# A change to a kernel

A Trainium2 kernel in Tile for eight cores. Each change is traced through the code before it is run; then its result is given, and at the end why.

## The inputs

From the reference program:

~~~python
kernel_name = 'mk_hybrid_d1_jaxref_r8_6378d1'
~~~

The reference program's inputs, by name, type and shape, before any split over the cores:

~~~text
L0_attn_a_x: bfloat16 [2, 1024, 512]
L0_attn_a_bv_q: bfloat16 [4, 128]
L0_attn_a_bv_k: bfloat16 [4, 128]
L0_attn_a_bv_v: bfloat16 [4, 128]
L0_attn_b_Wqkv: bfloat16 [512, 544]
L0_attn_b_Wo: bfloat16 [512, 512]
L0_ffn_weight: bfloat16 [512, 512]
L0_ffn_bias: bfloat16 [512]
L0_ffn_gate_w: bfloat16 [8, 512]
L0_ffn_in_channel_scale: bfloat16 [8, 512]
L0_ffn_out_channel_scale: bfloat16 [8, 512]
~~~

## The kernel

This version passes the check below.

~~~python
import numpy as np
import ml_dtypes
import concourse.bass as bass
from concourse import mybir
BF = mybir.dt.bfloat16
F32 = mybir.dt.float32
I32 = mybir.dt.int32
AF = mybir.ActivationFunctionType
OP = mybir.AluOpType
AX = mybir.AxisListType
EPS = 1e-5
NEG = -1e30
QLIM2 = 225.0
KLIM2 = 16.0
GROUPS = [list(range(8))]
def input_shard_spec():
    return {"L0_attn_a_x": ("core_a", None, None)}
def _tables():
    bf = ml_dtypes.bfloat16
    own = np.zeros((8, 128, 800), np.float32)
    for pid in range(8):
        j = pid % 4
        for ii in range(32):
            own[pid, 4 * ii + j, ii] = 1.0
        for r in range(32):
            for p in range(128):
                jj, ii = p // 32, p % 32
                if 4 * ii + jj > 4 * r + j:
                    for g in range(4):
                        own[pid, 32 * g + r, 32 + p] = NEG
                if p > 4 * r + j:
                    own[pid, r, 160 + p] = NEG
        kk = np.arange(512)
        kpos = 128 * (kk // 128) + 4 * (kk % 32) + (kk % 128) // 32
        qpos = 4 * np.arange(128) + j
        own[pid, :, 288:800] = np.where(kpos[None, :] > qpos[:, None], NEG, 0.0)
    com = np.zeros((128, 260 + 1024 + 2048 + 1024), np.float32)
    com[:, 0:128] = np.eye(128)
    rr = np.zeros((128, 4, 32))
    for p in range(128):
        rr[p, :, p % 32] = 1.0
    com[:, 128:256] = rr.reshape(128, 128)
    for p in range(128):
        if p % 32 < 16:
            com[p, 256 + p // 32] = 1.0
    kc = np.zeros((128, 8, 128))
    qc = np.zeros((128, 2, 8, 128))
    sm = np.zeros((128, 8, 128))
    slopes = np.array([2.0 ** (-0.25 * (h + 1)) for h in range(32)], np.float64).astype(np.float32)
    hi = slopes.astype(bf).astype(np.float32)
    lo = (slopes - hi).astype(bf).astype(np.float32)
    p = np.arange(128)
    klo = 4 * (p % 32) + p // 32
    for g in range(4):
        b = 32 * g + 16
        for kb in range(8):
            kc[b + 0, kb] = 128 * kb
            kc[b + 1, kb] = 128 * kb
            kc[b + 2, kb] = klo
            kc[b + 3, kb] = klo
            kc[b + 4, kb] = 1.0
            kc[b + 5, kb] = 1.0
        for m in range(8):
            h = 4 * m + g
            qc[b + 0, :, m] = hi[h]
            qc[b + 1, :, m] = lo[h]
            qc[b + 2, :, m] = hi[h]
            qc[b + 3, :, m] = lo[h]
            for hf in range(2):
                qc[b + 4, hf, m] = -slopes[h] * 4 * (128 * hf + np.arange(128))
            sm[h, m, b + 5] = 1.0
    com[:, 260:1284] = kc.reshape(128, 1024)
    com[:, 1284:3332] = qc.reshape(128, 2048)
    com[:, 3332:4356] = sm.reshape(128, 1024)
    return own.astype(bf), com.astype(bf)
def kernel(tc, ins, outs):
    nc = tc.nc
    own_np, com_np = _tables()
    own_d = nc.inline_tensor(own_np, name="own_tab")
    com_d = nc.inline_tensor(com_np, name="com_tab")
    idf_np = np.zeros((128, 130), np.float32)
    idf_np[:, 0:128] = np.eye(128)
    idf_np[:, 128] = (np.arange(128) % 32) < 16
    idf_np[:, 129] = 0.25 * idf_np[:, 128]
    idf_d = nc.inline_tensor(idf_np, name="idf_tab")
    x_in = ins["L0_attn_a_x"]
    with tc.sbuf_pool(name="sb", bufs=1) as sb, tc.sbuf_pool(name="wk", bufs=2) as wk, tc.sbuf_pool(
        name="pp", bufs=6
    ) as pp, tc.psum_pool(name="psc", bufs=2) as psc, tc.psum_pool(name="pav", bufs=2) as pav, tc.psum_pool(
        name="pgen", bufs=2
    ) as pgen:
        pidg = nc.gpsimd.partition_id()
        own = sb.tile([128, 800], BF, name="own")
        nc.gpsimd.dma_start(out=own[:], in_=own_d[bass.ds(pidg, 1)].squeeze(0))
        RG = {}
        x = sb.tile([128, 8, 512], BF, name="x")
        com = sb.tile([128, 4356], BF, name="com")
        xr = x_in[0].rearrange("(n p) d -> p n d", p=128)
        nc.sync.dma_start(out=x[:, 0:1], in_=xr[:, 0:1])
        nc.scalar.dma_start(out=x[:, 1:2], in_=xr[:, 1:2])
        nc.sync.dma_start(out=x[:, 2:4], in_=xr[:, 2:4])
        nc.scalar.dma_start(out=com[:, 0:260], in_=com_d[:, 0:260])
        idf = sb.tile([128, 130], F32, name="idf")
        bvr = sb.tile([4, 3, 128], BF, name="bvr")
        for i, k in enumerate("qkv"):
            nc.sync.dma_start(out=bvr[:, i], in_=ins["L0_attn_a_bv_" + k][:, :])
        nc.scalar.dma_start(out=idf[:], in_=idf_d[:, :])
        gwr = sb.tile([8, 512], BF, name="gwr")
        nc.sync.dma_start(out=gwr[:], in_=ins["L0_ffn_gate_w"][:, :])
        nc.sync.dma_start(out=x[:, 4:6], in_=xr[:, 4:6])
        nc.sync.dma_start(out=x[:, 6:8], in_=xr[:, 6:8])
        wraw = sb.tile([128, 4, 512], BF, name="wraw")
        nc.sync.dma_start(out=wraw[:], in_=ins["L0_ffn_weight"][:, :].rearrange("(n p) d -> p n d", p=128))
        wqr = sb.tile([128, 4, 544], BF, name="wqr")
        nc.sync.dma_start(out=wqr[:], in_=ins["L0_attn_b_Wqkv"][:, :].rearrange("(n p) d -> p n d", p=128))
        bir = sb.tile([4, 128], BF, name="bir")
        nc.sync.dma_start(out=bir[:], in_=ins["L0_ffn_bias"][:].rearrange("(b p) -> b p", b=4))
        ics = sb.tile([8, 512], BF, name="ics")
        nc.sync.dma_start(out=ics[:], in_=ins["L0_ffn_in_channel_scale"][:, :])
        ocs = sb.tile([8, 512], BF, name="ocs")
        nc.sync.dma_start(out=ocs[:], in_=ins["L0_ffn_out_channel_scale"][:, :])
        nc.sync.dma_start(out=com[:, 260:4356], in_=com_d[:, 260:4356])
        wo = sb.tile([128, 4, 512], BF, name="wo")
        nc.sync.dma_start(out=wo[:], in_=ins["L0_attn_b_Wo"][:, :].rearrange("(n p) c -> p n c", p=128))
        bib = sb.tile([128, 512], BF, name="bib")
        nc.sync.dma_start(out=bib[:], in_=ins["L0_ffn_bias"][:].partition_broadcast(128))
        ident = com[:, 0:128]
        RM = com[:, 128:256].rearrange("p (a b) -> p a b", a=4)
        gsel = com[:, 256:260]
        KC = com[:, 260:1284].rearrange("p (k c) -> p k c", k=8)
        QC = com[:, 1284:3332].rearrange("p (f m q) -> p f m q", f=2, m=8)
        SELM = com[0:32, 3332:4356].rearrange("p (m c) -> p m c", m=8)
        SEL = own[:, 0:32]
        LB = own[:, 32:160]
        LA = own[:, 160:288]
        MASKN = own[:, 288:800]
        nhalf = sb.tile([128, 8], F32, name="nhalf")
        nc.gpsimd.memset(nhalf[:], -0.5)
        onesb = sb.tile([128, 128], BF, name="onesb")
        nc.vector.memset(onesb[:], 1.0)
        ones512 = sb.tile([128, 128], BF, name="ones512")
        nc.vector.memset(ones512[:], 1.0 / 512.0)
        onesf = sb.tile([128, 1], F32, name="onesf")
        nc.vector.memset(onesf[:], 1.0)
        wqp = sb.tile([128, 4, 32, 32], BF, name="wqp")
        wkv = sb.tile([128, 4, 4, 32], BF, name="wkv")
        kvc = sb.tile([128, 4, 32], BF, name="kvc")
        rmask = idf[:, 128:129]
        kmask = idf[:, 129:130]
        VA = sb.tile([128, 8, 32], BF, name="VA")
        nc.gpsimd.memset(VA[:], 1.0)
        wz = sb.tile([128, 512], BF, name="wz")
        nc.vector.memset(wz[:], 0.0)
        scratch = pav.tile([128, 512], F32, name="scratch", tag="av")
        early = [True]
        tail = [False, 0]
        wn = [0]
        fm = [False]
        def warm(n, src):
            if n == 0:
                return
            to = scratch if early[0] else pav.tile([128, 512], F32, name="wt", tag="av") if tail[0] else gen([128, 512], name="wt")
            for _ in range(n):
                nc.tensor.matmul(to[:, 0 : src.shape[1]], lhsT=wz[:, 0:128], rhs=src, start=True, stop=True)
        def gen(shape, dt=F32, name="g"):
            tail[1] += 1
            if tail[0] and tail[1] % 2:
                return psc.tile(shape, dt, name=name, tag="sc")
            return pgen.tile(shape, dt, name=name, tag="gen")
        xn = sb.tile([128, 8, 512], BF, name="xn")
        kT = sb.tile([128, 4, 8, 128], BF, name="kT")
        qT = sb.tile([128, 4, 2, 128], BF, name="qT")
        xqT = sb.tile([128, 4, 2, 128], BF, name="xqT")
        ab = sb.tile([4, 3], F32, name="ab")
        bsg = sb.tile([4, 3, 128], F32, name="bsg")
        cT = sb.tile([128, 3, 4], F32, name="cT")
        tiny = sb.tile([4, 1], F32, name="tiny")
        nc.vector.memset(tiny[:], 1.2e-38)
        al4 = sb.tile([4, 3, 4], F32, name="al4")
        def binds():
            nc.scalar.activation(bsg[:], bvr[:], AF.Sign, bias=tiny[:])
            junk = sb.tile([4, 128], F32, name="junk")
            for i in range(3):
                nc.scalar.activation(junk[:], bvr[:, i], AF.Abs, scale=1.0 / 128.0, accum_out=ab[:, i : i + 1])
            for i in range(3):
                nc.gpsimd.tensor_scalar(al4[:, i], idf[0:4, 0:4], ab[:, i : i + 1], 0.0, op0=OP.mult, op1=OP.add)
            yield
            pt = gen([128, 3, 4])
            for i in range(3):
                nc.tensor.matmul(pt[:, i], lhsT=bsg[:, i], rhs=al4[:, i], start=True, stop=True)
            nc.vector.tensor_copy(cT[:], pt[:])
            nc.vector.tensor_tensor(cT[:, 0], cT[:, 0], cT[:, 1], op=OP.mult)
            nc.vector.tensor_scalar(cT[:, 2], cT[:, 2], 0.5, None, op0=OP.mult)
            yield
        SC = 4.0 * 128 ** (-0.5) / 2.0
        def ln0(hf):
            st = []
            for t2 in range(0, 4, 2):
                bs = wk.tile([128, 2, 6], F32, name="bs")
                mv = wk.tile([128, 2, 2], F32, name="mv")
                for t in range(2):
                    nc.vector.bn_stats(bs[:, t], x[:, 4 * hf + t2 + t])
                for t in range(2):
                    nc.vector.bn_aggr(mv[:, t], bs[:, t])
                ve = wk.tile([128, 2], F32, name="ve0")
                nc.vector.tensor_scalar(ve[:], mv[:, :, 1], EPS, None, op0=OP.add)
                r = wk.tile([128, 2], F32, name="r0")
                nc.gpsimd.tensor_tensor(r[:], ve[:], nhalf[:, 0:2], op=OP.pow)
                st.append((mv, r))
                yield
            for t2 in range(0, 4, 2):
                mv, r = st[t2 // 2]
                kb = 4 * hf + t2
                nm = wk.tile([128, 2], F32, name="nm0")
                nc.vector.scalar_tensor_tensor(nm[:], mv[:, :, 0], -1.0, r[:], op0=OP.mult, op1=OP.mult)
                for t in range(2):
                    nc.vector.tensor_scalar(xn[:, kb + t], x[:, kb + t], r[:, t : t + 1], nm[:, t : t + 1], op0=OP.mult, op1=OP.add)
                yield
                pk = psc.tile([128, 2, 4, 128], BF, name="pk", tag="sc")
                for t in range(2):
                    for h in range(4):
                        nc.tensor.transpose(pk[:, t, h], xn[:, kb + t, 128 * h : 128 * h + 128], ident)
                if hf == 0:
                    warm(2, xn[:, kb + 1])
                yield
                kv2 = kT[:, :, kb : kb + 2].rearrange("p h t c -> p t h c")
                nc.scalar.copy(kv2, pk[:])
                yield
        def attnA(hf, res):
            for h in range(4):
                eng, jj = nc.vector, RG["jv"]
                own_cols = kT[:, h, 4 * hf : 4 * hf + 4].rearrange("p t (i f) -> p t i f", f=4)[:, :, :, bass.ds(jj, 1)].squeeze(3)
                eng.tensor_scalar(
                    qT[:, h, hf].rearrange("p (t i) -> p t i", t=4), own_cols, cT[:, 0, h : h + 1], 0.0, op0=OP.mult, op1=OP.add
                )
            acc = pav.tile([128, 4, 128], F32, name="acc", tag="av")
            nkb = 4 * hf + 4
            first = [True]
            prev = None
            def sums(info, P):
                for z in range(2):
                    kb, q0, n = info[z]
                    for h in range(4):
                        vh = xn[:, kb, 128 * h : 128 * h + 128]
                        nc.tensor.matmul(acc[:, h, q0:128], lhsT=vh, rhs=onesb[:, 0:n], start=first[0], stop=False, skip_group_check=True)
                        first[0] = False
                        nc.tensor.matmul(acc[:, h, q0:128], lhsT=vh, rhs=P[:, z, h * n : h * n + n], start=False, stop=(kb == nkb - 1), skip_group_check=True)
            yield
            for kb2 in range(0, nkb, 2):
                ps = psc.tile([128, 2, 512], F32, name="psA", tag="sc")
                P = pp.tile([128, 2, 512], BF, name="PA", tag="P")
                info = []
                for z in range(2):
                    kb = kb2 + z
                    q0 = max(0, 32 * (kb - 4 * hf))
                    n = 128 - q0
                    diag = kb >= 4 * hf
                    pv = ps[:, z, 0 : 4 * n].rearrange("p (h q) -> p h q", h=4)
                    for h in range(4):
                        nc.tensor.matmul(pv[:, h], lhsT=kT[:, h, kb], rhs=qT[:, h, hf, q0:128], start=(h == 0), stop=False, skip_group_check=True)
                    if diag:
                        nc.tensor.matmul(pv[:, :, 0:32], lhsT=LA, rhs=RM, start=False, stop=True, skip_group_check=True)
                    info.append((kb, q0, n))
                if info[0][2] == info[1][2]:
                    nc.scalar.activation(P[:], ps[:], AF.Tanh, scale=SC)
                else:
                    for z in range(2):
                        w = 4 * info[z][2]
                        nc.scalar.activation(P[:, z, 0:w], ps[:, z, 0:w], AF.Tanh, scale=SC)
                if prev is not None:
                    sums(*prev)
                prev = (info, P)
                if kb2 == 0:
                    pr = gen([128, 4, 4, 32])
                    for t in range(4):
                        for h in range(4):
                            nc.tensor.matmul(pr[:, h, t], lhsT=x[:, 4 * hf + t, 128 * h : 128 * h + 128], rhs=SEL, start=(t == 0 and h == 0), stop=True, skip_group_check=True)
                    nc.scalar.copy(xqT[:, :, hf], pr[:].rearrange("p h t i -> p h (t i)"))
                yield
            sums(*prev)
            yield
            x1 = res
            for h in range(4):
                nc.vector.scalar_tensor_tensor(x1[:, h, hf], acc[:, h], cT[:, 2, h : h + 1], xqT[:, h, hf], op0=OP.mult, op1=OP.add)
            yield
        wbT = sb.tile([128, 4, 512], BF, name="wbT")
        gw1 = sb.tile([128, 4, 8], BF, name="gw1")
        biT = sb.tile([128, 4], F32, name="biT")
        wm = sb.tile([128, 544], BF, name="wm")
        def prep_gate():
            gs = sb.tile([8, 1], F32, name="gs")
            gwc = sb.tile([8, 512], BF, name="gwc")
            nc.scalar.activation(gwc[:], gwr[:], AF.Copy, scale=-1.0 / 512.0, accum_out=gs[:])
            nc.scalar.activation(gwc[:], gwr[:], AF.Identity, bias=gs[:])
            yield
            pg = gen([128, 5, 8], BF)
            for b in range(4):
                nc.tensor.transpose(pg[:, b], gwc[:, 128 * b : 128 * b + 128], ident[0:8, 0:8])
            nc.tensor.transpose(pg[:, 4, 0:4], bir[:], ident[0:4, 0:4])
            nc.vector.tensor_copy(gw1[:], pg[:, 0:4])
            nc.vector.tensor_copy(biT[:], pg[:, 4, 0:4])
            yield
        def prep_w():
            for hb in range(4):
                pw = gen([128, 4, 128], BF)
                for ob in range(4):
                    nc.tensor.transpose(pw[:, ob], wraw[:, ob, 128 * hb : 128 * hb + 128], ident)
                nc.scalar.activation(wbT[:, hb], pw[:].rearrange("p a b -> p (a b)"), AF.Sign)
                if hb % 2 == 1:
                    yield
        def win(t, c0):
            return bass.AP(t.tensor, t.offset + c0, [list(t.ap[0]), [16, 16], [1, 32]])
        def prep_qkv():
            pm = gen([128, 512])
            pm2 = gen([128, 32])
            for b in range(4):
                nc.tensor.matmul(pm2[:], lhsT=ones512[:], rhs=wqr[:, b, 512:544], start=(b == 0), stop=(b == 3))
            for b in range(4):
                nc.tensor.matmul(pm[:], lhsT=ones512[:], rhs=wqr[:, b, 0:512], start=(b == 0), stop=(b == 3))
            nc.scalar.copy(wm[:, 512:544], pm2[:])
            nc.scalar.copy(wm[:, 0:512], pm[:])
            yield
            nc.gpsimd.tensor_tensor(kvc[:], wqr[:, :, 512:544], wm[:, 512:544].unsqueeze(1).to_broadcast([128, 4, 32]), op=OP.subtract)
            nc.gpsimd.tensor_copy(wkv[:], kvc[:].unsqueeze(2).to_broadcast([128, 4, 4, 32]))
            yield
        def prep_win(eng, mh, b):
            eng.tensor_tensor(wqp[:, b, 16 * mh : 16 * mh + 16], win(wqr[:, b], 256 * mh), win(wm[:], 256 * mh), op=OP.subtract)
        def ffn1(x1, x2, wn):
            f2 = lambda t: t.rearrange("p b f q -> p b (f q)")
            pm = gen([128, 256], name="pm2")
            for b in range(4):
                nc.tensor.matmul(pm[:], lhsT=ones512[:], rhs=f2(x1[:])[:, b], start=(b == 0), stop=(b == 3))
            pms = wk.tile([128, 256], BF, name="pms2")
            nc.scalar.copy(pms[:], pm[:])
            ss, r = stats2(x1, lambda b: gw1[:, b], 8, wn)
            yield
            mx = wk.tile([128, 2], F32, name="mx2")
            nc.vector.reduce_max(mx[:], ss[:, :, 2:10], axis=AX.X)
            sd = wk.tile([128, 2, 8], F32, name="sd2")
            nc.vector.tensor_tensor(sd[:], ss[:, :, 2:10], mx[:].unsqueeze(2).to_broadcast([128, 2, 8]), op=OP.subtract)
            e = wk.tile([128, 2, 8], F32, name="e2")
            sm = wk.tile([128, 2], F32, name="sm2")
            for f in range(2):
                nc.scalar.activation(e[:, f], sd[:, f], AF.Exp, scale=r[:, f : f + 1], accum_out=sm[:, f : f + 1])
            xc = wk.tile([128, 4, 256], BF, name="xc2")
            nc.vector.tensor_tensor(xc[:], f2(x1[:]), pms[:].unsqueeze(1).to_broadcast([128, 4, 256]), op=OP.subtract)
            yield
            rc = wk.tile([128, 2], F32, name="rc2")
            nc.vector.reciprocal(rc[:], sm[:])
            rr = wk.tile([128, 2], F32, name="rr2")
            nc.vector.tensor_tensor(rr[:], rc[:], r[:], op=OP.mult)
            rt = wk.tile([128, 2, 2, 8], BF, name="rt2")
            nc.vector.tensor_tensor(rt[:, 0], e[:], rc[:].unsqueeze(2).to_broadcast([128, 2, 8]), op=OP.mult)
            nc.vector.tensor_tensor(rt[:, 1], e[:], rr[:].unsqueeze(2).to_broadcast([128, 2, 8]), op=OP.mult)
            prt = gen([8, 2, 2, 128], BF, name="prt2")
            for z in range(2):
                for f in range(2):
                    nc.tensor.transpose(prt[:, z, f], rt[:, z, f], ident)
            rT = wk.tile([8, 2, 256], BF, name="rT2")
            nc.vector.tensor_copy(rT[:], prt[:].rearrange("p z f q -> p z (f q)"))
            yield
            xpb = wk.tile([128, 4, 256], BF, name="xpb2")
            for b in range(4):
                nc.gpsimd.tensor_scalar(xpb[:, b], f2(x1[:])[:, b], 1.0, biT[:, b : b + 1], op0=OP.mult, op1=OP.add)
            hT = wk.tile([128, 4, 256], BF, name="hT2")
            for b2 in range(0, 4, 2):
                pi = gen([128, 2, 256], name="pi2")
                for b in range(2):
                    nc.tensor.matmul(pi[:, b], lhsT=ics[:, 128 * (b2 + b) : 128 * (b2 + b) + 128], rhs=rT[:, 0], start=True, stop=True)
                nc.vector.tensor_tensor(hT[:, b2 : b2 + 2], xc[:, b2 : b2 + 2], pi[:], op=OP.mult)
            po = psc.tile([128, 4, 256], F32, name="po2", tag="sc")
            for b in range(4):
                nc.tensor.matmul(po[:, b], lhsT=ocs[:, 128 * b : 128 * b + 128], rhs=rT[:, 1], start=True, stop=True)
            osc = wk.tile([128, 4, 256], F32, name="osc2")
            nc.scalar.copy(osc[:], po[:])
            yield
            t = wk.tile([128, 4, 256], BF, name="t2")
            for o2 in range(0, 4, 2):
                pmn = gen([128, 2, 256], name="pmn2")
                for b in range(4):
                    for ob in range(2):
                        nc.tensor.matmul(pmn[:, ob], lhsT=wbT[:, b, 128 * (o2 + ob) : 128 * (o2 + ob) + 128], rhs=hT[:, b], start=(b == 0 and ob == 0), stop=(b == 3), skip_group_check=True)
                nc.vector.tensor_tensor(t[:, o2 : o2 + 2], pmn[:], osc[:, o2 : o2 + 2], op=OP.mult)
            for o2 in range(0, 4, 2):
                nc.vector.tensor_tensor(f2(x2[:])[:, o2 : o2 + 2], t[:, o2 : o2 + 2], xpb[:, o2 : o2 + 2], op=OP.add)
            yield
        def stats2(xT, cols, n, wn):
            st = gen([128, 2, 18], name="st2")
            for f in range(2):
                for b in range(4):
                    nc.tensor.matmul(st[:, f, 0:1], lhsT=xT[:, b, f], rhs=ones512[:, 0:1], start=(b == 0 and f == 0), stop=(b == 3), skip_group_check=True)
                for b in range(4):
                    nc.tensor.matmul(st[:, f, 2 : 2 + n], lhsT=xT[:, b, f], rhs=cols(b), start=False, stop=(b == 3), skip_group_check=True)
            sq = wk.tile([128, 4, 2, 128], BF, name="sq2")
            for f in range(2):
                nc.vector.tensor_tensor(sq[:, :, f], xT[:, :, f], xT[:, :, f], op=OP.mult)
                for b in range(4):
                    nc.tensor.matmul(st[:, f, 1:2], lhsT=sq[:, b, f], rhs=ones512[:, 0:1], start=False, stop=(b == 3), skip_group_check=True)
            warm(wn, sq[:, 0:2].rearrange("p a b c -> p (a b c)"))
            ss = wk.tile([128, 2, 18], F32, name="ss2")
            nc.vector.tensor_copy(ss[:, :, 0 : 2 + n], st[:, :, 0 : 2 + n])
            nv = wk.tile([128, 2, 2], F32, name="nv2")
            nc.vector.tensor_tensor(nv[:, 0], ss[:, :, 0], ss[:, :, 0], op=OP.mult)
            nc.vector.scalar_tensor_tensor(nv[:, 1], ss[:, :, 1], EPS, nv[:, 0], op0=OP.add, op1=OP.subtract)
            r = wk.tile([128, 2], F32, name="r2")
            nc.gpsimd.tensor_tensor(r[:], nv[:, 1], nhalf[:, 0:2], op=OP.pow)
            return ss, r
        def ffn2(xT, sq, res, wn):
            evict = nc.scalar.copy if wn else nc.vector.tensor_copy
            pm = gen([128, 128], name="pm")
            for b in range(4):
                nc.tensor.matmul(pm[:], lhsT=ones512[:], rhs=xT[:, b], start=(b == 0), stop=(b == 3))
            st = gen([128, 10], name="st")
            for b in range(4):
                nc.tensor.matmul(st[:, 0:1], lhsT=xT[:, b], rhs=ones512[:, 0:1], start=(b == 0), stop=(b == 3))
            for b in range(4):
                nc.tensor.matmul(st[:, 2:10], lhsT=xT[:, b], rhs=gw1[:, b], start=(b == 0), stop=(b == 3))
            for b in range(4):
                nc.tensor.matmul(st[:, 1:2], lhsT=sq[:, b], rhs=ones512[:, 0:1], start=(b == 0), stop=(b == 3))
            pms = wk.tile([128, 128], F32, name="pms")
            evict(pms[:], pm[:])
            nv = wk.tile([128, 2], F32, name="nv")
            nc.vector.tensor_scalar(nv[:, 0:1], st[:, 0:1], st[:, 0:1], None, op0=OP.mult)
            nc.vector.scalar_tensor_tensor(nv[:, 1:2], st[:, 1:2], EPS, nv[:, 0:1], op0=OP.add, op1=OP.subtract)
            ss = wk.tile([128, 10], F32, name="ss")
            nc.vector.tensor_copy(ss[:], st[:])
            r = wk.tile([128, 1], F32, name="r")
            nc.gpsimd.tensor_tensor(r[:], nv[:, 1:2], nhalf[:, 0:1], op=OP.pow)
            mx = wk.tile([128, 1], F32, name="mx")
            nc.vector.reduce_max(mx[:], ss[:, 2:10], axis=AX.X)
            sd = wk.tile([128, 8], F32, name="sd")
            nc.vector.tensor_scalar(sd[:], ss[:, 2:10], mx[:], None, op0=OP.subtract)
            warm(wn, wz[:])
            xc = wk.tile([128, 4, 128], BF, name="xc")
            nc.vector.tensor_tensor(xc[:], xT[:], pms[:].unsqueeze(1).to_broadcast([128, 4, 128]), op=OP.subtract)
            yield
            e = wk.tile([128, 8], F32, name="e")
            sm = wk.tile([128, 2], F32, name="sm")
            nc.scalar.activation(e[:], sd[:], AF.Exp, scale=r[:], accum_out=sm[:, 0:1])
            nc.vector.reciprocal(sm[:, 1:2], sm[:, 0:1])
            rt = wk.tile([128, 2, 8], BF, name="rt")
            nc.vector.tensor_scalar(rt[:, 0], e[:], sm[:, 1:2], None, op0=OP.mult)
            nc.vector.tensor_scalar(rt[:, 1], e[:], sm[:, 1:2], r[:], op0=OP.mult, op1=OP.mult)
            yield
            prt = gen([8, 2, 128], BF, name="prt")
            for z in range(2):
                nc.tensor.transpose(prt[:, z], rt[:, z], ident)
            rT = wk.tile([8, 2, 128], BF, name="rT")
            nc.vector.tensor_copy(rT[:], prt[:])
            px = gen([128, 4, 128], BF, name="px")
            for b in range(4):
                nc.tensor.transpose(px[:, b], xT[:, b], ident)
            if wn:
                warm(1, wz[:])
            yield
            hT = wk.tile([128, 4, 128], BF, name="hT")
            pis = [gen([128, 2, 128], name="pi") for _ in range(2)]
            for b in range(4):
                nc.tensor.matmul(pis[b // 2][:, b % 2], lhsT=ics[:, 128 * b : 128 * b + 128], rhs=rT[:, 0], start=True, stop=True)
            xpb = wk.tile([128, 512], BF, name="xpb")
            nc.vector.tensor_tensor(xpb[:], px[:].rearrange("p a b -> p (a b)"), bib[:], op=OP.add)
            for b2 in range(2):
                nc.vector.tensor_tensor(hT[:, 2 * b2 : 2 * b2 + 2], xc[:, 2 * b2 : 2 * b2 + 2], pis[b2][:], op=OP.mult)
            po = gen([128, 512], name="po")
            nc.tensor.matmul(po[:], lhsT=rT[:, 1], rhs=ocs[:], start=True, stop=True)
            osc = wk.tile([128, 512], F32, name="osc")
            evict(osc[:], po[:])
            yield
            x4 = wk.tile([128, 512], BF, name="x4")
            t = wk.tile([128, 512], BF, name="t")
            for c in range(2):
                cs = slice(256 * c, 256 * c + 256)
                pmn = gen([128, 256], name="pmn")
                for b in range(4):
                    nc.tensor.matmul(pmn[:], lhsT=hT[:, b], rhs=wbT[:, b, cs], start=(b == 0), stop=(b == 3))
                nc.vector.tensor_tensor(t[:, cs], pmn[:], osc[:, cs], op=OP.mult)
                nc.vector.tensor_tensor(x4[:, cs], t[:, cs], xpb[:, cs], op=OP.add)
                if c == 0:
                    yield
            res.append(x4)
            yield
        QT = sb.tile([128, 2, 8, 128], BF, name="QT")
        KV = sb.tile([128, 258], BF, name="KV")
        EV = sb.tile([128, 8, 258], BF, name="EV")
        KU = sb.tile([128, 8, 128], BF, name="KU")
        KM = x[:].rearrange("p (g a) (k c) -> p g a k c", a=2, c=128)
        VT = sb.tile([32, 8, 128], BF, name="VT")
        vv = sb.tile([128, 2], F32, name="vv")
        vs = sb.tile([128, 2], F32, name="vs")
        flag = [sb.tile([1, 1], I32, name=f"flag{i}") for i in range(2)]
        def qkv(x2, wn):
            f2 = lambda t: t.rearrange("p b f q -> p b (f q)")
            pkv = gen([128, 256], name="pkv")
            for b in range(4):
                nc.tensor.matmul(pkv[:], lhsT=wkv[:, b].rearrange("p g c -> p (g c)"), rhs=f2(x2[:])[:, b], start=(b == 0), stop=(b == 3))
            pks = wk.tile([128, 256], F32, name="pks")
            nc.scalar.copy(pks[:], pkv[:])
            ss, r = stats2(x2, lambda b: kvc[:, b, 0:16], 16, wn)
            yield
            pqs = []
            for hf in range(2):
                pq = psc.tile([128, 8, 128], F32, name="pq", tag="sc")
                for m in range(8):
                    if m == 6 and hf == 0:
                        prb = gen([128, 2, 128], name="prb")
                        for f in range(2):
                            nc.tensor.matmul(prb[:, f], lhsT=r[:, f : f + 1].to_broadcast([128, 128]), rhs=idf[:, 0:128], start=True, stop=True)
                    for b in range(4):
                        w = wqp[:, b, 4 * m : 4 * m + 4].rearrange("p g c -> p (g c)")
                        nc.tensor.matmul(pq[:, m], lhsT=w, rhs=x2[:, b, hf], start=(b == 0), stop=(b == 3))
                pqs.append(pq)
            rb = wk.tile([128, 2, 2, 128], F32, name="rb")
            nc.scalar.copy(rb[:, 0], prb[:])
            nc.scalar.activation(rb[:, 1], prb[:], AF.Copy, scale=rmask)
            kn = wk.tile([128, 2, 16], F32, name="kn")
            nc.vector.scalar_tensor_tensor(kn[:], ss[:, :, 2:18], 0.25, r[:].unsqueeze(2).to_broadcast([128, 2, 16]), op0=OP.mult, op1=OP.mult)
            k2 = wk.tile([128, 2, 16], F32, name="k2")
            nc.vector.tensor_tensor(k2[:], kn[:], kn[:], op=OP.mult)
            ks = wk.tile([128, 2], F32, name="ks")
            nc.vector.reduce_sum(ks[:], k2[:], axis=AX.X)
            nc.vector.tensor_copy(KV[:, 256:258], ks[:])
            nc.vector.tensor_tensor(KV[:, 0:256], pks[:], rb[:, 0].rearrange("p f q -> p (f q)"), op=OP.mult)
            with tc.collective(replica_groups=GROUPS, shared_outs=[EV[:]], sems=1) as cc:
                (recv,) = cc.sems
                inc = cc.remote_dma_broadcast_einops(EV[:], KV[:], remote_sem=recv, repeat="R p f -> S p R f")
                cc.wait_inc(recv, inc, acquire=[EV[:]])
            yield
            q2s = [sb.tile([128, 8, 128], BF, name=f"q2{f}") for f in range(2)]
            q1 = sb.tile([128, 8, 128], F32, name="q1")
            def qt(hf):
                q2 = q2s[hf]
                pq = q1 if hf else pqs[0]
                for mh in range(2):
                    ms = slice(4 * mh, 4 * mh + 4)
                    nc.vector.tensor_tensor(QT[:, hf, ms], pq[:, ms], rb[:, 1, hf].unsqueeze(1).to_broadcast([128, 4, 128]), op=OP.mult)
                    if hf == 0:
                        nc.vector.tensor_tensor(QT[:, hf, ms], QT[:, hf, ms], QC[:, hf, ms], op=OP.add)
                        nc.scalar.activation(q2[:, ms], QT[:, hf, ms], AF.Square)
                        nc.scalar.copy(q1[:, ms], pqs[1][:, ms])
                if hf:
                    nc.vector.tensor_tensor(QT[:, hf], QT[:, hf], QC[:, hf], op=OP.add)
                    nc.vector.tensor_tensor(q2[:], QT[:, hf], QT[:, hf], op=OP.mult)
            def norms(hf):
                pn = gen([128, 8, 4], name="pn")
                for m in range(8):
                    nc.tensor.matmul(pn[:, m], lhsT=q2s[hf][:, m], rhs=gsel, start=(m == 0), stop=True, skip_group_check=True)
                qm = wk.tile([128, 1], F32, name="qm")
                nc.vector.reduce_max(qm[:], pn[:].rearrange("p a b -> p (a b)"), axis=AX.X)
                nc.vector.tensor_scalar(vv[:, hf : hf + 1], qm[:], QLIM2, None, op0=OP.is_gt)
            km = wk.tile([128, 1], F32, name="km")
            def judge(hf):
                nc.vector.tensor_scalar(vs[:, hf : hf + 1], km[:], KLIM2, vv[:, hf : hf + 1], op0=OP.is_gt, op1=OP.add)
                pf = gen([1, 1], name="pf")
                nc.tensor.matmul(pf[:], lhsT=onesf[:], rhs=vs[:, hf : hf + 1], start=True, stop=True)
                return pf
            qt(0)
            warm(4, wz[:])
            norms(0)
            warm(3, wz[:])
            yield
            src = EV[:, bass.ds(RG["b4v"], 4), 0:256].rearrange("p j (k i) -> p k j i", k=8)
            def ku(k):
                nc.vector.scalar_tensor_tensor(
                    KU[:, k].rearrange("p (j i) -> p j i", j=4), src[:, k], kmask, KC[:, k].rearrange("p (j i) -> p j i", j=4), op0=OP.mult, op1=OP.add
                )
            nc.vector.reduce_max(km[:], EV[:, :, 256:258], axis=AX.XY)
            pf = judge(0)
            ku(0)
            nc.vector.tensor_copy(flag[0][:], pf[:])
            srcv = EV[0:32, bass.ds(RG["b4a"], 4), 0:256].rearrange("p j (k i) -> p k j i", k=8)
            for z in range(2):
                nc.scalar.copy(VT[:, 4 * z : 4 * z + 4].rearrange("p k (j i) -> p k j i", j=4), srcv[:, 4 * z : 4 * z + 4])
            warm(4, wz[:])
            yield
            ku(1)
            ku(2)
            ku(3)
            for k4 in range(0, 8, 4):
                if k4:
                    for k in range(4, 8):
                        ku(k)
                for g in range(4):
                    nc.sync.dma_start(out=KM[32 * g : 32 * g + 32, g, k4 // 4], in_=KU[32 * g : 32 * g + 32, k4 : k4 + 4])
            pv = gen([128, 8, 32], BF, name="pv")
            for k in range(8):
                nc.tensor.transpose(pv[:, k], VT[:, k], ident[0:32, 0:32])
            nc.vector.tensor_copy(VA[:, :, 0:16], pv[:, :, 16:32])
            yield
            qt(1)
            yield
            norms(1)
            yield
            nc.vector.tensor_copy(flag[1][:], judge(1)[:])
            yield
        def guard(hf):
            fv = nc.values_load(flag[hf][0:1, 0:1], engines=[mybir.EngineType.PE, mybir.EngineType.DVE], min_val=0, max_val=256)
            with tc.If(fv > 0):
                mx = wk.tile([128, 32, 2], F32, name="mxn")
                for c in range(hf + 1):
                    for h in range(32):
                        m, g = h // 4, h % 4
                        rows = slice(32 * g, 32 * g + 32)
                        pt = gen([128, 1, 512], name="pt")
                        nc.tensor.matmul(
                            pt[:, 0], lhsT=QT[rows, hf, m], rhs=KU[rows, 4 * c : 4 * c + 4].rearrange("p k q -> p (k q)"), start=True, stop=True
                        )
                        if c == hf:
                            sm = wk.tile([128, 512], F32, name="smn")
                            nc.vector.tensor_tensor(sm[:], pt[:, 0], MASKN, op=OP.add)
                            nc.vector.reduce_max(mx[:, h, c : c + 1], sm[:], axis=AX.X)
                        else:
                            nc.vector.reduce_max(mx[:, h, c : c + 1], pt[:, 0], axis=AX.X)
                if hf == 1:
                    nc.vector.tensor_tensor(mx[:, :, 0], mx[:, :, 0], mx[:, :, 1], op=OP.max)
                nm = wk.tile([128, 32], BF, name="nmn")
                nc.vector.tensor_scalar(nm[:], mx[:, :, 0], -1.0, None, op0=OP.mult)
                ptn = gen([32, 128], BF, name="ptn")
                nc.tensor.transpose(ptn[:], nm[:], ident)
                nmT = wk.tile([32, 128], BF, name="nmT")
                nc.vector.tensor_copy(nmT[:], ptn[:])
                for mh in range(2):
                    pmx = gen([128, 4, 128], name="pmx")
                    for m in range(4):
                        nc.tensor.matmul(pmx[:, m], lhsT=SELM[:, 4 * mh + m], rhs=nmT[:], start=True, stop=True)
                    ms = slice(4 * mh, 4 * mh + 4)
                    nc.vector.tensor_tensor(QT[:, hf, ms], QT[:, hf, ms], pmx[:], op=OP.add)
        def attnB(hf, res):
            av = [pav.tile([128, 4, 128], F32, name=f"av{u}", tag="av") for u in range(2)]
            last_kb = 4 * hf + 3
            items = []
            for kb in range(4 * hf + 4):
                q0 = max(0, 32 * (kb - 4 * hf))
                items += [(kb, q0, m0, m1) for m0, m1 in ([(0, 4), (4, 8)] if q0 < 64 else [(0, 8)])]
            def scores(it, Ps, gps):
                kb, q0, m0, m1 = it
                n = 128 - q0
                w = (m1 - m0) * n
                diag = kb >= 4 * hf
                for gp in gps:
                    full = fm[0] and (gp == 0 or kb >= 4 * hf + 2)
                    ps = psc.tile([128, 2, 512], F32, name="psB", tag="sc")
                    for z in range(2):
                        rows = slice(0, 128) if full else slice(64 * gp + 32 * z, 64 * gp + 32 * z + 32)
                        kl = KM[:, 2 * gp + z, kb // 4, kb % 4] if full else KU[rows, kb]
                        nc.tensor.matmul(
                            ps[:, z, 0:w].rearrange("p (m q) -> p m q", q=n), lhsT=kl, rhs=QT[rows, hf, m0:m1, q0:128], start=True, stop=not diag, skip_group_check=True
                        )
                    if diag:
                        for z in range(2):
                            rows = slice(0, 128) if full else slice(64 * gp + 32 * z, 64 * gp + 32 * z + 32)
                            for ma in range(m0, m1, 4):
                                pv = ps[:, z, 0:w].rearrange("p (m q) -> p m q", q=n)[:, ma - m0 : ma - m0 + 4, 0:32]
                                nc.tensor.matmul(pv, lhsT=LB[rows], rhs=RM[rows], start=False, stop=True, skip_group_check=True)
                    P = pp.tile([128, 2, 512], BF, name="PB", tag="P")
                    nc.scalar.activation(P[:, :, 0:w], ps[:, :, 0:w], AF.Exp)
                    Ps.append(P)
            def values(it, Ps):
                kb, q0, m0, m1 = it
                n = 128 - q0
                for ma in range(m0, m1, 4):
                    for g in range(4):
                        nc.tensor.matmul(
                            av[ma // 4][32 * g : 32 * g + 32, :, q0:128],
                            lhsT=VA[:, kb],
                            rhs=Ps[g // 2][:, g % 2, (ma - m0) * n : (ma - m0 + 4) * n].rearrange("p (m q) -> p m q", q=n),
                            start=(kb == 0),
                            stop=(kb == last_kb),
                            skip_group_check=True,
                        )
            prev = None
            for it in items:
                Ps = []
                scores(it, Ps, (0,))
                warm(wn[0], wz[:])
                yield
                scores(it, Ps, (1,))
                if prev is not None:
                    values(*prev)
                prev = (it, Ps)
            yield
            if hf:
                res.append([wk.tile([128, 4, 128], BF, name=f"ar{mh}") for mh in range(2)])
                nc.vector.tensor_copy(res[-1][0][:, :, 0:96], av[0][:, :, 0:96])
                nc.scalar.copy(res[-1][1][:, :, 0:96], av[1][:, :, 0:96])
            values(*prev)
            res.append(av)
            yield
        def post(av, x2, res, mid):
            if mid:
                ars = [wk.tile([128, 4, 128], BF, name=f"ar{mh}") for mh in range(2)]
                for mh in range(2):
                    nc.vector.tensor_copy(ars[mh][:], av[0][mh][:])
            else:
                ars = av[0]
                nc.vector.tensor_copy(ars[0][:, :, 96:128], av[1][0][:, :, 96:128])
                nc.scalar.copy(ars[1][:, :, 96:128], av[1][1][:, :, 96:128])
            yield
            rec = wk.tile([128, 8, 4], F32, name="rec")
            at = wk.tile([128, 8, 4, 16], BF, name="at")
            pTs = [gen([128, 4, 4, 32], BF, name="pT") for mh in range(2)]
            for mh in range(2):
                for m in range(4):
                    nc.tensor.transpose(pTs[mh][:, m].rearrange("p a b -> p (a b)"), ars[mh][:, m], ident)
                ms = slice(4 * mh, 4 * mh + 4)
                nc.vector.reciprocal(rec[:, ms], pTs[mh][:, :, :, 16])
            for mh in range(2):
                pT = pTs[mh]
                ms = slice(4 * mh, 4 * mh + 4)
                nc.vector.tensor_tensor(at[:, ms], pT[:, :, :, 0:16], rec[:, ms].unsqueeze(3).to_broadcast([128, 4, 4, 16]), op=OP.mult)
            if not mid:
                warm(3, wz[:])
            yield
            aT = wk.tile([128, 4, 128], BF, name="aT")
            for b2 in range(0, 4, 2):
                pa = gen([128, 2, 128], BF, name="pa")
                for b in range(2):
                    nc.tensor.transpose(pa[:, b], at[:, 2 * (b2 + b) : 2 * (b2 + b) + 2].rearrange("p a b c -> p (a b c)"), ident)
                nc.vector.tensor_copy(aT[:, b2 : b2 + 2], pa[:])
            if not mid:
                warm(2, wz[:])
            yield
            x3 = wk.tile([128, 4, 128], BF, name="x3")
            sq = wk.tile([128, 4, 128], BF, name="sq")
            for o2 in range(0, 4, 2):
                px = gen([128, 2, 128], name="pxo")
                for ob in range(2):
                    for b in range(4):
                        nc.tensor.matmul(px[:, ob], lhsT=wo[:, b, 128 * (o2 + ob) : 128 * (o2 + ob) + 128], rhs=aT[:, b], start=(b == 0), stop=(b == 3))
                nc.vector.tensor_tensor(x3[:, o2 : o2 + 2], x2[:, o2 : o2 + 2], px[:], op=OP.add)
                nc.vector.tensor_tensor(sq[:, o2 : o2 + 2], x3[:, o2 : o2 + 2], x3[:, o2 : o2 + 2], op=OP.mult)
                if o2 == 0:
                    yield
            res.append((x3, sq))
            yield
        EO = [[sb.tile([128, 8, 256], BF, name=f"EO{i}{c}") for c in range(2)] for i in range(2)]
        def ship(hf, xo):
            o = outs[0][:, :, :].rearrange("b (h i j) d -> h i b j d", h=2, j=4)
            with tc.collective(replica_groups=GROUPS, shared_outs=[EO[hf][0][:], EO[hf][1][:]], sems=2) as cc:
                incs = [
                    cc.remote_dma_broadcast_einops(EO[hf][c][:], xo[:, 256 * c : 256 * c + 256], remote_sem=cc.sems[c], repeat="R p f -> S p R f")
                    for c in range(2)
                ]
                for c in range(2):
                    cc.wait_inc(cc.sems[c], incs[c], acquire=[EO[hf][c][:]])
            for c in range(2):
                for b in range(2):
                    (nc.sync if b == 0 or hf == 0 else nc.scalar).dma_start(
                        out=o[hf, :, b, :, 256 * c : 256 * c + 256], in_=EO[hf][c][:, 4 * b : 4 * b + 4]
                    )
        def main():
            def go(g, n=1000):
                for _ in range(n):
                    if next(g, 0) == 0:
                        return
            R = {k: [] for k in ("ava", "avb", "x3a", "x3b", "x4a", "x4b")}
            x1 = sb.tile([128, 4, 2, 128], BF, name="x1")
            x2 = sb.tile([128, 4, 2, 128], BF, name="x2")
            pidv = nc.vector.partition_id()
            RG["b4v"] = nc.vector.snap((pidv // 4) * 4)
            RG["jv"] = nc.vector.snap(pidv % 4)
            pida = nc.scalar.partition_id()
            RG["b4a"] = nc.scalar.snap((pida // 4) * 4)
            warm(16, wz[:])
            l0, l1, bi, pg = ln0(0), ln0(1), binds(), prep_gate()
            pw, pq = prep_w(), prep_qkv()
            go(l0, 2)
            go(bi, 1)
            go(l0)
            go(l1, 1)
            warm(4, wz[:])
            go(pg, 1)
            go(bi)
            a0 = attnA(0, x1)
            go(a0, 1)
            go(l1, 1)
            warm(4, kT[:, 0, 0:4].rearrange("p a b -> p (a b)"))
            go(a0, 1)
            go(l1, 1)
            go(a0, 1)
            go(l1, 1)
            go(l1, 1)
            go(a0, 1)
            go(l1)
            go(a0)
            a1 = attnA(1, x1)
            go(pq, 1)
            go(pg)
            go(pw, 1)
            go(a1, 1)
            warm(2, kT[:, 0, 4:8].rearrange("p a b -> p (a b)"))
            go(pq)
            for b in range(3):
                prep_win(nc.gpsimd, 0, b)
            for b in range(4):
                prep_win(nc.vector, 1, b)
            go(a1, 2)
            go(pw)
            go(a1)
            for a in range(2):
                nc.sync.dma_start(out=KM[:, :, a].rearrange("p g k c -> p g (k c)"), in_=wz[:].unsqueeze(1).to_broadcast([128, 4, 512]))
            f = ffn1(x1, x2, 8)
            go(f, 2)
            prep_win(nc.gpsimd, 0, 3)
            warm(3, wz[:])
            go(f, 1)
            warm(1, wz[:])
            go(f)
            q = qkv(x2, 0)
            go(q, 4)
            guard(0)
            early[0] = False
            wn[0] = 2
            b0 = attnB(0, R["ava"])
            go(b0, 1)
            go(q, 1)
            go(b0, 1)
            go(q, 1)
            wn[0] = 0
            fm[0] = True
            go(b0, 1)
            go(b0, 1)
            go(q, 1)
            go(b0, 1)
            go(q)
            go(b0, 1)
            guard(1)
            go(b0, 1)
            b1 = attnB(1, R["avb"])
            go(b1, 1)
            go(b0)
            p0 = post(R["ava"], x2[:, :, 0], R["x3a"], True)
            go(p0, 1)
            go(b1, 1)
            for ful in (False, True, False, False):
                go(p0, 1)
                fm[0] = ful
                go(b1, 1)
            f2 = ffn2(*R["x3a"][0], R["x4a"], 0)
            for ful in (True, True, True, False, False, False):
                go(f2, 1)
                fm[0] = ful
                go(b1, 1)
            fm[0] = True
            go(f2)
            ship(0, R["x4a"][0])
            go(b1)
            tail[0] = True
            go(post(R["avb"], x2[:, :, 1], R["x3b"], False))
            go(ffn2(*R["x3b"][0], R["x4b"], 4))
            ship(1, R["x4b"][0])
        E = mybir.EngineType
        with tc.manual_schedule(engines={E.PE, E.DVE, E.Activation, E.Pool}):
            main()
~~~

## The check

Each version is built for the chip and then run in the instruction-level simulator with its race detector on. The run must end, and the outputs must be finite and agree with the reference within bounds. A version can fail by a data race, a semaphore race, a deadlock, NaN or inf, wrong values, a read of memory that it has not written, or a refusal by the build. The simulator fills memory that was never written with NaN and refuses most reads of bytes that still belong to an earlier tile. Tile gives a tile its slot at its first write; tiles of one tag take their slots in the order in which the code first writes them, while other ready work may be reordered; a deadlock over slots is found when the kernel is built.

## Change 1, to the kernel above

~~~diff
--- before.py
+++ after.py
@@ -564,6 +564,7 @@
                     KU[:, k].rearrange("p (j i) -> p j i", j=4), src[:, k], kmask, KC[:, k].rearrange("p (j i) -> p j i", j=4), op0=OP.mult, op1=OP.add
                 )
             nc.vector.reduce_max(km[:], EV[:, :, 256:258], axis=AX.XY)
+            RG["ku"] = ku
             pf = judge(0)
             ku(0)
             nc.vector.tensor_copy(flag[0][:], pf[:])
@@ -594,7 +595,10 @@
             yield
         def guard(hf):
             fv = nc.values_load(flag[hf][0:1, 0:1], engines=[mybir.EngineType.PE, mybir.EngineType.DVE], min_val=0, max_val=256)
-            with tc.If(fv > 0):
+            with tc.If(fv > -1):
+                if hf == 0:
+                    for k in range(1, 4):
+                        RG["ku"](k)
                 mx = wk.tile([128, 32, 2], F32, name="mxn")
                 for c in range(hf + 1):
                     for h in range(32):
~~~

### Trace

1. Hunks. Hunk 1 stores the closure `ku` as `RG["ku"]` in the Python dictionary and emits no instruction. Hunk 2 changes `fv > 0` to `fv > -1` for both guards, and for `hf == 0` emits `ku(1)`, `ku(2)`, `ku(3)` at the head of the block. Buffers newly touched there: `KU[:, 1:4]` written, `EV`, `idf` and the `KC` columns of `com` read. No tag, shape or semaphore is named.

2. Is the name set before use? `go(q, 4)` runs qkv to its fourth yield. The yields come after `stats2`, after the collective, after `norms(0)`, and after `ku(0)` with the VT copies. `RG["ku"]` is stored in that fourth segment, and `guard(0)` follows. The name exists.

3. Is the condition now always true? The flag counts partitions over a limit, `min_val=0, max_val=256`, so fv is 0 or more and exceeds -1 under a signed compare. Both bodies execute. PE and DVE load the same flag, and every body instruction is `nc.tensor` or `nc.vector`, so the two engines that branch are the two that work. Whether the builder handles a compare with a negative constant specially is not printed.

4. Does guard(0) read unwritten KU? With c=0 it reads `KU[rows, 0:4]`. At that point only `ku(0)` has run outside; `ku(1)` to `ku(3)` in qkv come at a later `go(q, 1)`. Without hunk 2's loop these would be NaN. `for k in range(1, 4): RG["ku"](k)` writes k=1,2,3 over all 128 partitions before the first matmul, so blocks 0..3 are complete.

5. Are ku's operands legal inside the block? `src` is indexed by `RG["b4v"]`, snapped on `nc.vector`, the engine that runs it. EV was acquired by `cc.wait_inc(recv, inc, acquire=[EV[:]])` and already read by `reduce_max(km...)`. EV and KC both start at partition 0, so the two-quadrant hazard does not arise.

6. PSUM in the body. `pt` is one 2 KiB bank, two gen slots. h=0 takes one, h=1 the other, h=2 reuses the first after DVE has read h=0; h=31 ends the same way. Row tiles 32g differ between neighbours, but neighbours lie in different banks, and reuse of a bank waits for the DVE read. The Trainium skill's PSUM page warns about different row tiles in one bank; that release separates them. Live gen tiles on entry: `pn` and `pf` have both been read by DVE, so the slots free up.

7. Is the value right for hf=0? `MASKN` uses kpos = 128*(kk//128)+4*(kk%32)+(kk%128)//32, matching KU's column order j*32+i, and qpos = 4i+j. Query 0 of j=0 sees key 0, so every row has a finite maximum. `nm` is -max in bf16, shape [128,32]; it transposes to [32,128]. SELM has a one at h, m=h//4, partition 32g+21. `pmx` therefore adds -max only on row b+5.

8. What does row b+5 hold? QT there is pq times rmask, 0 since p%32=21, plus QC 0. After the guard it is exactly the bf16 of -max. KC row b+5 is 1.0 for every kb, and kmask is 0 there. All keys of one query are shifted alike, and `rec` divides by the shifted sum, so the result is unchanged up to rounding; the largest exponential is near 1, so no zero sum.

9. Does the full path see the shift? KM copies all 32 rows of each group of KU, row 21 included, with other groups zero. The full and row-sliced scores carry the same shift. The diagonal LB mask is added separately.

10. guard(1). It follows the complete `go(q)`, so KU 0..7 and `QT[:,1]` are written. c=0 takes plain maxima, c=1 adds MASKN on the local half; then `mx[:, :, 0]` combines with `mx[:, :, 1]`. All 64 columns are written before that. b1 starts afterwards, so every read of `QT[:, 1]` for scores sees the shift.

11. Rewrites and overlaps. Later `ku(1..3)` rewrites KU with identical values; guard(0)'s PE reads precede it and Tile tracks that WAR. `QT[:, 0]` is rewritten by DVE after the ACT Square read, tracked likewise. attnB(0) is emitted after guard(0).

12. PSUM data: the four `pmx` matmuls each use start=True on disjoint columns of one bank. Clearing bits leaves data, and none accumulates, so the four results survive.

13. Weighing: the riskiest new access is the KU[1:4] read in guard(0), closed by the three added ku calls. A softmax shift is neutral. Remaining doubt lies in the negative compare and a block formerly never taken. The forecast is a pass.

Verdict before the run: it passes the check (chance of passing: 83 in 100).

### Result

The version passed the check.

## Why change 1 passed

A near version read memory that it had not written, or went out of bounds:

~~~text
concourse.bass_interp.WorkerFailure: Worker process crashed during simulation: 1 (exit code 1), 2 (exit code 1), 4 (exit code 1), 5 (exit code 1), 6 (exit code 1), 7 (exit code 1), 8 (exit code 1)
Worker 1 raised RuntimeError: Attempt to read data for sbuf tensor KU_180 (id: 44) accessed memory that's partially uninitialized
(The other workers' errors are in this exception's `raised`, and on stderr.)
~~~

From that version to this one:

~~~diff
--- before.py
+++ after.py
@@ -565,4 +565,5 @@
                 )
             nc.vector.reduce_max(km[:], EV[:, :, 256:258], axis=AX.XY)
+            RG["ku"] = ku
             pf = judge(0)
             ku(0)
@@ -596,4 +597,7 @@
             fv = nc.values_load(flag[hf][0:1, 0:1], engines=[mybir.EngineType.PE, mybir.EngineType.DVE], min_val=0, max_val=256)
             with tc.If(fv > -1):
+                if hf == 0:
+                    for k in range(1, 4):
+                        RG["ku"](k)
                 mx = wk.tile([128, 32, 2], F32, name="mxn")
                 for c in range(hf + 1):
~~~

The place that could most easily have broken is the score loop of `guard(0)`. With `c` = 0 it reads `KU[rows, 0:4]`. At that point `go(q, 4)` has ended with `ku(0)` only; the `ku(1)`, `ku(2)`, `ku(3)` of `qkv` come in the next segment, run by a later `go(q, 1)`.

In the kernel before the change, `with tc.If(fv > 0):` kept that read from running unless the flag was raised. With `fv > -1` and a flag of 0 to 256 the block always runs.

The near version differs only by lacking `RG["ku"] = ku` and the three calls. Its message names `KU_180` as "partially uninitialized". The message does not name the reading instruction, but in the code's order the `pt` matmul of `guard(0)` is the only reader of blocks 1 to 3 ahead of the `qkv` segment that writes them; block 0 was already written. The added `RG["ku"](k)` for k = 1, 2, 3 fills them first, on the Vector engine, and Tile orders the matmuls behind those writes. The deciding rule, no read of unwritten memory, comes from the stated check and the message.

The values hold because the guard adds minus the row maximum on row `b + 5`, where `KC` is 1.0 for every `kb` and `kmask` is 0. Every key of a query shifts alike, and `rec` divides the shift out.

The trace in hindsight. The forecast was right, and for the right cause: step 4 decided it by finding blocks 1 to 3 unwritten and closing them with the added loop.

One step has false words. Step 3 says "The flag counts partitions over a limit". `judge` adds two tests per partition, `km` over `KLIM2` and the `vv` bit, so a partition gives 0 to 2 and the sum over 128 can reach 256, as `max_val=256` has it. The conclusion stands.

The open doubt over the negative compare is settled in the simulator: the near version's crash on `KU_180` fits an arm that was entered, and this version built and passed. Behaviour on a chip was not run.

To carry over. When a condition is changed so that a rarely taken block always runs, list every buffer slice the block reads and check that each is written before that point, since the old condition may have hidden a read that comes too early.
